# A change to a kernel

A Trainium2 kernel in raw Bass. Each change is traced through the code before it is run; then its result is given, and at the end why.

## The inputs

From the reference program:

~~~python
kernel_name = 'mk_adj_preln_d1_adj_r2_0b76ef'
_drawn_inputs = setup_inputs
def setup_inputs(seed: int=0):
    np.random.seed(seed)
    _w = jnp.asarray
    def _rec_inputs():
        import jax
        import jax.numpy as jnp
        _gk = jax.random.key(seed)
        x = -0.0005207 + 1.001 * jax.random.normal(jax.random.fold_in(_gk, 1), (4096, 128), jnp.float32)
        _w = (1.0 + jnp.arange(4096, dtype=jnp.float32)) ** (-0.5)
        _w = _w / _w.mean()
        _pij = jnp.clip(0.00195312 * _w[:, None] * _w[None, :], 0.0, 1.0)
        _a = jax.random.uniform(jax.random.fold_in(_gk, 2), (4096, 4096)) < _pij
        adj = _a.astype(jnp.int32)
        return (x, adj)
    x, adj = _rec_inputs()
    def _L0_gnn_setup():
        import jax, jax.numpy as jnp
        import numpy as np
        N, IN_DIM, OUT_DIM = (4096, 128, 128)
        NEG_INF = -1000000000.0
        key = jax.random.key(seed)
        k1, k2, k3, k4 = jax.random.split(key, 4)
        X = jax.random.normal(k1, (N, IN_DIM), dtype=jnp.float32)
        A = jax.random.randint(k2, (N, N), 0, 2).astype(jnp.int32)
        W_fc = jax.random.normal(k3, (IN_DIM, OUT_DIM), dtype=jnp.float32) * (1.0 / np.sqrt(IN_DIM))
        b_fc = jnp.zeros((OUT_DIM,), dtype=jnp.float32)
        w_att = jax.random.normal(k4, (2 * OUT_DIM,), dtype=jnp.float32) * (1.0 / np.sqrt(2 * OUT_DIM))
        b_att = jnp.zeros((), dtype=jnp.float32)
        return {'X': X, 'A': A, 'W_fc': W_fc, 'b_fc': b_fc, 'w_att': w_att, 'b_att': b_att}
    _L0_gnn_all = _L0_gnn_setup()
    _L0_gnn_in = {k: v for k, v in _L0_gnn_all.items() if k in ('W_fc', 'b_fc', 'w_att', 'b_att')}
    del _L0_gnn_all
    return {'x': x, 'adj': adj, 'L0_gnn_W_fc': _L0_gnn_in['W_fc'], 'L0_gnn_b_fc': _L0_gnn_in['b_fc'], 'L0_gnn_w_att': _L0_gnn_in['w_att'], 'L0_gnn_b_att': _L0_gnn_in['b_att']}
def setup_inputs(seed=0):
    import zlib
    import numpy as np
    out = dict(_drawn_inputs(seed))
    spreads = {'L0_gnn_b_fc': (0.0, 0.1)}
    factors = {}
    for name, (base, spread) in spreads.items():
        noise = np.random.default_rng([zlib.crc32(name.encode()), seed]).standard_normal(out[name].shape)
        drawn = base * np.exp(spread * noise) if base else spread * noise
        out[name] = jnp.asarray(drawn.astype(out[name].dtype))
    for name, factor in factors.items():
        out[name] = (out[name] * factor).astype(out[name].dtype)
    return out
~~~

## The kernel

This version passes the check below. Parts that the changes do not touch are left out, as marked.

~~~python
from contextlib import ExitStack
import concourse.bass as bass
from concourse import mybir
P = 128
BLOCK = 512
ALU = mybir.AluOpType
ACT = mybir.ActivationFunctionType
BF16 = mybir.dt.bfloat16
F32 = mybir.dt.float32
F32R = mybir.dt.float32r
I32 = mybir.dt.int32
AX_X = mybir.AxisListType.X
# ... lines 13 to 16 left out
MAX_SPREAD = 60.0
LOWEST_SCORE = -9.0e8
# ... lines 19 to 38 stand in the diff
    PER = BLOCK // P
# ... lines 40 to 78 stand in the diff
        relu_T = sb("relu_T", [P, 2, PER * D], F32)
        weighted = sb("weighted", [P, 2, PER * D], F32)
# ... lines 81 to 87 stand in the diff
        w_T = w_T_and_a[:, 0:D]
        a_cols = w_T_and_a[:, D:D + 2]
# ... lines 90 to 93 left out
        lines = sb("lines", [P, 3 * D + 1], F32)
        b_row = lines[:, 0:D]
        a_row = lines[:, D:3 * D].rearrange("p (c d) -> p c d", c=2)
        b_att_col = lines[:, 3 * D:3 * D + 1]
        ident = sb("ident", [P, P], F32)
        ones_row = sb("ones_row", [1, P], F32)
        mean_wide = sb("mean_wide", [P, P], F32)
        mean_H = sb("mean_H", [P, D], F32)
        stats = sb("stats", [P, T, 6], F32)
        neg_mean = sb("neg_mean", [P, T], F32)
# ... lines 104 to 116 left out
        den = sb("den", [P, T], F32)
# ... lines 118 to 121 left out
        ab_prod = a_wide[:]
        b_logits = sb("b_logits", [P, 2], F32)
# ... lines 124 to 134 stand in the diff
        gen_sums_T = sums[:, 0, 0:P]
        gen_neg_max = sb("gen_neg_max", [P, 1], F32)
        gen_sum = sb("gen_sum", [P, 1], F32)
        gen_inv_sum = sb("gen_inv_sum", [P, 1], F32)
        d_scratch = nc.dram_tensor("d_scratch", [P, T], F32)
        bank = ctx.enter_context(nc.psum_tensor("bank", [P, 8, BLOCK], F32))
        ps_v = bank[:, 0, 0:2 * D]
        ps_lines = bank[:, 1, 0:3 * D + 1]
        ps_turned = bank[:, TURN_BANK, :]
        ps_features = bank[:, FEATURE_BANK, :]
        ps_mean = bank[:, MEAN_BANK, 0:P]
        ps_mean_H = bank[:, MEAN_BANK, P:2 * P]
# ... lines 147 to 153 left out
        first_landed = [sem(f"first_landed{i}") for i in range(2)]
        pair_landed = [sem(f"pair_landed{c}") for c in range(RING)]
        next_to_last_landed = sem("next_to_last_landed")
        last_landed = [sem(f"last_landed{i}") for i in range(4)]
        cleared = sem("cleared")
        half_steep_ready = sem("half_steep_ready")
        ones_ready = sem("ones_ready")
        constants_ready = sem("constants_ready")
        a_wide_ready = sem("a_wide_ready")
        v_in_psum = sem("v_in_psum")
        vector_chain = sem("vector_chain")
        means_ready = sem("means_ready")
        relu_ready = sem("relu_ready")
# ... lines 167 to 172 left out
        w_parts_ready = sem("w_parts_ready")
# ... lines 174 to 178 left out
        high_ready = sem("high_ready")
        low_ready = sem("low_ready")
        masks_ready = sem("masks_ready")
        shares_ready = sem("shares_ready")
# ... lines 183 to 188 stand in the diff
        last_results_ready = sem("last_results_ready")
        row_sum_ready = sem("row_sum_ready")
        mean_in_psum = sem("mean_in_psum")
        mean_wide_ready = sem("mean_wide_ready")
        mean_H_in_psum = sem("mean_H_in_psum")
        mean_H_ready = sem("mean_H_ready")
# ... lines 195 to 218 left out
        def unit_landed(engine, n):
            pair = n // 2
            if pair == 0:
                engine.wait_ge(first_landed[n], 16)
            elif n == LAST - 1:
                engine.wait_ge(next_to_last_landed, 16)
# ... lines 225 to 240 stand in the diff
            def load_x(k):
                tiles = slice(*STAGES[k])
# ... lines 243 to 266 stand in the diff
            for m in range(1, PER, 2):
                row = T - PER + m
                sp.wait_ge(last_results_ready, m + 1)
                sp.dma_start(out_v[:, row, :], x_sb[:, row, :]).then_inc(out_stored, 16)
            sp.wait_ge(path_chosen, 1)
            general = sp.value_load(flag[0:1, 0:1], min_val=0, max_val=1)
            with sp.If(general != 0):
                sp.wait_ge(gen_d_ready, 1)
                sp.dma_start(d_scratch.ap(), d_logit[:]).then_inc(gen_d_stored, 16)
                sp.wait_ge(gen_d_stored, 16)
                sp.dma_start(gen_d, d_scratch.ap().rearrange("p t -> (p t)").partition_broadcast(P)).then_inc(gen_d_landed, 16)
                sp.wait_ge(out_stored, 16 * (LAST_GROUP + PER))
                with sp.Fori(0, T) as s:
                    sp.wait_ge(gen_tile_free, s + 1)
                    sp.dma_start(gen_adj, adj_v[:, bass.ds(s, 1), :].rearrange("p o j -> p (o j)")).then_inc(gen_rows_landed, 16)
                    sp.dma_start(gen_x[:], x_v[:, bass.ds(s, 1), :].rearrange("p o d -> p (o d)")).then_inc(gen_rows_landed, 16)
                    sp.wait_ge(gen_result_ready, s + 1)
                    sp.dma_start(out_v[:, bass.ds(s, 1), :].rearrange("p o d -> p (o d)"), gen_x[:]).then_inc(gen_out_stored, 16)
                    sp.wait_ge(gen_out_stored, s * 16 + 16)
                    sp.sem_inc(gen_tile_free, 1)
            sp.end_ifs()
        @block.gpsimd
        def _(pool):
            nc.gpsimd.memset(ident[:], 0.0).then_inc(cleared, 1)
            nc.gpsimd.memset(ones_row[:], 1.0).then_inc(ones_ready, 1)
            pool.wait_ge(cleared, 1)
            nc.gpsimd.affine_select(out=ident[:], in_=ident[:], compare_op=ALU.not_equal, fill=1.0, base=0,
                                    pattern=[[-1, P]], channel_multiplier=1).then_inc(constants_ready, 1)
            nc.gpsimd.memset(half_steep[:], -0.5 * STEEP).then_inc(half_steep_ready, 1)
            pool.wait_ge(w_T_and_a_landed, 16)
            nc.gpsimd.tensor_copy(a_wide[:], a_cols.unsqueeze(2).to_broadcast([P, 2, P])).then_inc(a_wide_ready, 1)
            pool.wait_ge(neg_min_ready, 1)
            nc.gpsimd.partition_all_reduce(neg_min_all[:], neg_min[:], P, RMAX).then_inc(neg_min_all_ready, 1)
        @block.scalar
        def _(act):
            act.dma_start(w_T_and_a[:], w_fc_t_and_a).then_inc(w_T_and_a_landed, 16)
            act.dma_start(line[:], b_a_b_att.unsqueeze(0)).then_inc(line_landed, 16)
            act.dma_start(w_sb[:], w_fc).then_inc(w_landed, 16)
            def take_turned(c):
                act.wait_ge(turned, c + 1)
                if c >= 2:
                    act.wait_ge(features_in_psum, c - 1)
                nc.scalar.copy(relu_T[:, c % 2, :], ps_turned).then_inc(relu_T_ready, 1)
            def weigh(u):
                t0, t1 = SPLITS[u]
                act.wait_ge(features_in_psum, t0 // PER + 1)
                if u >= 2:
                    act.wait_ge(low_ready, u - 1)
                for t in range(t0, t1):
                    at = slice((t - t0) * D, (t - t0 + 1) * D)
                    of = slice(t % PER * D, (t % PER + 1) * D)
                    last = nc.scalar.activation(weighted[:, u % 2, at], ps_features[:, of], ACT.Copy, scale=w_over_std[:, t:t + 1])
                last.then_inc(weighted_ready, 1)
            def take_high(u):
                t0, t1 = SPLITS[u]
                act.wait_ge(high_bits_ready, u + 1)
                nc.scalar.copy(features[:, t0:t1, 0, 0:D],
                               high_bits[:, u % 2, 0:(t1 - t0) * D].bitcast(F32).rearrange("p (t d) -> p t d", d=D)).then_inc(high_ready, 1)
            def relu_tiles(t0, t1):
                for t in range(t0, t1):
                    nc.scalar.activation(relu[:, t, :], x_sb[:, t, :], ACT.Relu, bias=neg_mean[:, t:t + 1]).then_inc(relu_ready, 1)
            def row_weights_of(k):
# ... lines 329 to 334 stand in the diff
            nc.scalar.copy(v_rows[:].rearrange("p c d -> p (c d)"), ps_v).then_inc(v_rows_ready, 1)
            take_turned(0)
            relu_tiles(4, 8)
            act.wait_ge(lines_in_psum, 1)
            nc.scalar.copy(lines[:], ps_lines).then_inc(lines_ready, 1)
# ... lines 340 to 359 left out
            take_high(4)
            weigh(5)
# ... lines 362 to 394 stand in the diff
                act.dma_start(out_v[:, row, :], x_sb[:, row, :]).then_inc(out_stored, 16)
            act.wait_ge(out_stored, 16 * (LAST_GROUP + PER))
            act.wait_ge(path_chosen, 1)
            general = act.value_load(flag[0:1, 0:1], min_val=0, max_val=1)
            with act.If(general != 0):
                with act.Fori(0, T) as s:
# ... lines 401 to 403 left out
                    for k in range(CHUNKS):
# ... lines 405 to 407 left out
                        nc.scalar.copy(weighted[:, k % 2, :], ps_transposed[k % 2]).then_inc(gen_probs_T_ready, 1)
                    act.wait_ge(gen_products, s * CHUNKS + CHUNKS)
                    nc.scalar.copy(gen_sums_T, ps_gen_sums).then_inc(gen_sums_T_ready, 1)
            act.end_ifs()
        @block.vector
        def _(dve):
            chain = [0]
            def link(ins):
                chain[0] += 1
# ... lines 417 to 438 stand in the diff
                if t in (STAGES[1][0], STAGES[2][0], STAGES[3][0]):
                    dve.wait_ge(x_landed[STAGE_OF[t]], 16)
# ... lines 441 to 447 left out
            def sum_of_halves(k):
                tiles = slice(*SPANS[k])
                return nc.vector.tensor_tensor(neg_mean[:, tiles], stats[:, tiles, 4], stats[:, tiles, 1], ALU.add)
            def negative_mean(k):
                tiles = slice(*SPANS[k])
                return nc.vector.tensor_scalar(neg_mean[:, tiles], neg_mean[:, tiles], -0.5, None, ALU.mult)
            def deviations(k, between):
                tiles = slice(*SPANS[k])
                def step(ins, i):
# ... lines 457 to 486 left out
            def scores(k, last_dot=None):
                tiles = slice(*STAGES[k])
# ... lines 489 to 491 left out
            def row_weights(k):
                tiles = slice(*STAGES[k])
# ... lines 494 to 499 left out
            def split(u):
                t0, t1 = SPLITS[u]
                cols = (t1 - t0) * D
                dve.wait_ge(weighted_ready, u + 1)
                if u >= 2:
                    dve.wait_ge(high_ready, u - 1)
                nc.vector.tensor_scalar(high_bits[:, u % 2, 0:cols], weighted[:, u % 2, 0:cols].bitcast(I32), HIGH_BITS, None,
                                        ALU.bitwise_and).then_inc(high_bits_ready, 1)
                dve.wait_ge(high_bits_ready, u + 1)
# ... lines 509 to 522 stand in the diff
                link(nc.vector.tensor_scalar(inv_den[:, rows], den[:, rows], TINY, None, ALU.max))
                link(nc.vector.reciprocal(inv_den[:, rows], inv_den[:, rows]))
            def add_sums(g, tiles):
                r0, width = GROUPS[g]
                for part in range(2):
# ... lines 528 to 534 stand in the diff
                        link(last)
                    else:
                        last.then_inc(sums_read, 1)
            def add_means(g, tiles, done):
                r0, width = GROUPS[g]
                if g < LAST_GROUP:
                    dve.wait_ge(sums_read, g + 1)
                for b in tiles:
                    row = r0 + b
                    last = nc.vector.scalar_tensor_tensor(out=x_sb[:, row, :], in0=mean_H[:], scalar=is_empty[:, row:row + 1],
                                                          in1=x_sb[:, row, :], op0=ALU.mult, op1=ALU.add)
                    if done is last_results_ready or b == width - 1:
                        last.then_inc(done, 1)
# ... lines 548 to 587 left out
            link(last)
            link(sum_of_halves(2))
# ... lines 590 to 662 stand in the diff
                    link(nc.vector.tensor_tensor(fits[:, 1:2], b_logits[:, 0:1], b_logits[:, 1:2], ALU.add))
# ... lines 664 to 666 left out
                    link(nc.vector.tensor_tensor(fits[:, 1:2], fits[:, 1:2], v_square[:], ALU.add))
# ... lines 668 to 685 stand in the diff
            dve.wait_ge(path_chosen, 1)
            general = dve.value_load(flag[0:1, 0:1], min_val=0, max_val=1)
            with dve.If(general != 0):
                dve.wait_ge(last_results_ready, PER)
                nc.vector.tensor_scalar(d_logit[:], d_raw[:], b_logits[:, 1:2], None, ALU.add).then_inc(gen_d_ready, 1)
# ... lines 691 to 726 left out
        def _(pe):
# ... lines 728 to 733 left out
            nc.tensor.matmul(ps_lines, ones_row[:], line[:], start=True, stop=True).then_inc(lines_in_psum, 1)
            def turn(c):
                pe.wait_ge(relu_ready, PER * c + PER)
                if c == 0:
                    pe.wait_ge(constants_ready, 1)
                else:
                    pe.wait_ge(relu_T_ready, c)
                for q in range(PER):
                    last = nc.tensor.transpose(ps_turned[:, q * P:(q + 1) * P], relu[:, PER * c + q, :], ident[:])
                last.then_inc(turned, 1)
            def features_of(c):
                pe.wait_ge(relu_T_ready, c + 1)
                if c == 0:
                    pe.wait_ge(w_landed, 16)
                else:
                    pe.wait_ge(weighted_ready, split_of(PER * c - 1) + 1)
                for q in range(PER):
                    last = nc.tensor.matmul(ps_features[:, q * D:(q + 1) * D], relu_T[:, c % 2, q * P:(q + 1) * P], w_sb[:],
                                            start=True, stop=True)
                last.then_inc(features_in_psum, 1)
            def masks_of(n):
# ... lines 755 to 795 stand in the diff
                if local_of(n) == 0:
# ... lines 797 to 808 left out
            turn(1)
# ... lines 810 to 837 stand in the diff
            with pe.If(general != 0):
# ... lines 839 to 860 left out
def kernel(x, adj, L0_gnn_W_fc, L0_gnn_b_fc, L0_gnn_w_att, L0_gnn_b_att):
# ... lines 862 to 868 left out
    tiles = n // P
    adj_t = adj.reshape(P, tiles, P, tiles).transpose(3, 2, 1, 0).reshape(tiles, P, n)
    parts = {}
    for g, (r0, width) in enumerate(GROUPS):
        step = 4 if width == 4 else 2
# ... lines 874 to 882 left out
    ins = [nc.dram_tensor(k, v.shape, mybir.dt.from_np(v.dtype), kind="ExternalInput").ap() for k, v in arrays.items()]
# ... lines 884 to 886 left out
~~~

## The check

Each version is built for the chip and then run in the instruction-level simulator with its race detector on. The run must end, and the outputs must be finite and agree with the reference within bounds. A version can fail by a data race, a semaphore race, a deadlock, NaN or inf, wrong values, a read of memory that it has not written, or a refusal by the build. The simulator fills memory that was never written with NaN and refuses most reads of bytes that still belong to an earlier tile. The race detector takes semaphore waits and drains, with what follows from them, as order. Queue order serves between TensorE's matmuls and transposes, except in the row-tile case below; on another engine it does not order a compute instruction's write after an earlier compute instruction's read, whatever the distance. It also counts as data races, when nothing orders them, two engines on one PSUM bank and 32-partition quadrant, reads included; two matmuls from different row tiles of one tiling mode into one bank and quadrant; and two Pool instructions in which different Q7 cores both read or both write the same 16 partitions, the cores being counted from each operand's start partition. A wait on an engine's compute instruction covers its earlier compute instructions. Most reads of SBUF or PSUM bytes last written under another tensor's name are refused, padding included.

## Change 1, to the kernel above

~~~diff
--- before.py
+++ after.py
@@ -19,20 +19,34 @@
 HALF_NORM = 5.7
 HIGH_BITS = -4096
 STEEP = 1000.0
-GROUPS = [(0, 6), (6, 7), (13, 8), (21, 7), (28, 4)]
-BANKS = [[0, 1, 2, 3, 4, 5], [6, 0, 1, 2, 3, 4, 5], [6, 0, 1, 2, 3, 4, 5, 7], [6, 0, 1, 2, 3, 4, 5], [4, 5, 6, 7]]
-ORDERS = [range(6), range(7), range(8), range(7), (3, 2, 0, 1)]
+GROUPS = [(0, 6), (6, 6), (12, 8), (20, 8), (28, 4)]
+BANKS = [[0, 1, 2, 3, 4, 5], [0, 1, 2, 3, 4, 5], [6, 7, 0, 1, 2, 3, 4, 5], [0, 1, 2, 3, 6, 7, 4, 5], [0, 1, 2, 3]]
+PLACES = [0, 6, 0, 8]
+SEGMENTS = [(0, 0, 16), (1, 0, 16), (0, 16, 32), (1, 16, 32), (2, 0, 32), (3, 0, 32), (4, 0, 32)]
+COPIED = [0, 1, 4, 5]
+ADDED = [2, 3]
 TURN_BANK, FEATURE_BANK, MEAN_BANK = 6, 7, 7
 RING = 4
-MASKS = 4
+RING_COLS = 24 * BLOCK
+MASK_COLS = 20 * BLOCK
 STAGES = [(0, 4), (4, 8), (8, 16), (16, 32)]
 SPANS = [(0, 8), (8, 16), (16, 32)]
-def units_of(tiles):
+def units_of():
     out = []
-    for g, (_, width) in enumerate(GROUPS):
-        step = 4 if width == 4 else 2
-        out += [(g, t, step) for t in range(0, tiles, step)]
+    for s, (g, t0, t1) in enumerate(SEGMENTS):
+        step = 4 if GROUPS[g][1] == 4 else 2
+        out += [(s, g, t, step) for t in range(t0, t1, step)]
     return out
+def places_of(widths, cols):
+    begins, before = [], []
+    at = 0
+    for n, width in enumerate(widths):
+        at = 0 if at + width > cols else at
+        over = [m for m in range(n) if begins[m] < at + width and at < begins[m] + widths[m]]
+        begins.append(at)
+        before.append(over[-1] if over else None)
+        at += width
+    return begins, before
 def gnn_kernel(nc, x, adj_0, adj_1, adj_2, adj_3, adj_4, adj, w_fc, w_fc_t_and_a, b_a_b_att, out):
     N, D = x.shape
     T = N // P
@@ -40,39 +54,43 @@
     CHUNKS = T // PER
     STAGE_OF = [next(k for k, (t0, t1) in enumerate(STAGES) if t0 <= t < t1) for t in range(T)]
     adj_g = [adj_0, adj_1, adj_2, adj_3, adj_4]
-    UNITS = units_of(T)
-    FIRST = [min(n for n, u in enumerate(UNITS) if u[0] == g) for g in range(len(GROUPS))]
-    COUNT = [sum(u[0] == g for u in UNITS) for g in range(len(GROUPS))]
+    UNITS = units_of()
+    FIRST = [min(n for n, u in enumerate(UNITS) if u[0] == s) for s in range(len(SEGMENTS))]
+    COUNT = [sum(u[0] == s for u in UNITS) for s in range(len(SEGMENTS))]
+    WIDTH = [GROUPS[g][1] for g, _, _ in SEGMENTS]
+    COLS = [step * GROUPS[g][1] * P for _, g, _, step in UNITS]
+    MASK_AT, MASK_BEFORE = places_of(COLS, MASK_COLS)
+    PAIR_AT, PAIR_BEFORE = places_of([2 * c for c in COLS[::2]], RING_COLS)
     LAST = len(UNITS) - 1
     LAST_PAIR = LAST // 2
     LAST_GROUP = len(GROUPS) - 1
+    LAST_SEGMENT = len(SEGMENTS) - 1
     SPLITS = [(0, 1), (1, 2), (2, 4)] + [(t, t + PER) for t in range(PER, T, PER)]
     assert D == P and all(c % 4 == 0 for c in COUNT)
     WIDE = 2 * (D + 1)
     def split_of(t):
         return next(i for i, (t0, t1) in enumerate(SPLITS) if t0 <= t < t1)
     SHARE = 512
-    SHARED = [n for n, u in enumerate(UNITS) if 20 <= n < LAST and n - FIRST[u[0]] >= 4]
+    SHARED = [n for n, u in enumerate(UNITS) if 20 <= n < LAST and (u[0] in (3, 4) or n - FIRST[u[0]] >= 4)]
     def shared_before(n):
         return sum(m < n for m in SHARED)
-    def tiles_before(g):
-        return GROUPS[g][0]
+    def sums_before(s):
+        return sum(WIDTH[:s])
     def local_of(n):
         return n - FIRST[UNITS[n][0]]
     def closes(n):
-        return UNITS[n][0] < LAST_GROUP and local_of(n) >= COUNT[UNITS[n][0]] - 2
-    def copies_before(g, b):
-        for before in range(g - 1, -1, -1):
-            if BANKS[g][b] in BANKS[before]:
-                return tiles_before(before) + BANKS[before].index(BANKS[g][b]) + 1
-        return 0
+        return UNITS[n][0] < LAST_SEGMENT and local_of(n) >= COUNT[UNITS[n][0]] - 2
+    def copied_before(s):
+        return sum(WIDTH[r] for r in COPIED if r < s)
+    def added_before(s):
+        return sum(WIDTH[r] for r in ADDED if r < s)
     with ExitStack() as ctx:
         def sb(name, shape, dt):
             return ctx.enter_context(nc.sbuf_tensor(name, shape, dt))
         def sem(name):
             return ctx.enter_context(nc.semaphore(name))
-        ring = sb("ring", [P, RING, 8 * BLOCK], I32)
-        mask = sb("mask", [P, MASKS, 4 * BLOCK], F32R)
+        ring = sb("ring", [P, RING_COLS], I32)
+        mask = sb("mask", [P, MASK_COLS], F32R)
         x_sb = sb("x_sb", [P, T, D], F32)
         relu = sb("relu", [P, T, D], F32)
         features = sb("features", [P, T, 2, D + 1], F32R)
@@ -81,7 +99,7 @@
         high_bits = sb("high_bits", [P, 2, PER * D], I32)
         row_sum = weighted[:, 0, :].rearrange("p (t d) -> p t d", t=PER)
         ones_over_n = weighted[:, 1, 0:P]
-        sums = sb("sums", [P, 8, WIDE], F32)
+        sums = sb("sums", [P, 16, WIDE], F32)
         half_steep = sb("half_steep", [P, 1], F32)
         w_sb = sb("w_sb", [P, D], F32)
         w_T_and_a = sb("w_T_and_a", [P, D + 2], F32)
@@ -124,11 +142,10 @@
         v_square = sb("v_square", [P, 1], F32)
         fits = sb("fits", [P, 2], F32)
         flag = sb("flag", [P, 1], I32)
-        wide = ring[:].rearrange("p r n -> p (r n)")[:, 0:4 * N].rearrange("p (b j) -> p b j", j=N)
-        gen_adj = wide[:, 0, :]
-        gen_d = wide[:, 1, :].bitcast(F32)
-        gen_score = wide[:, 2, :].bitcast(F32)
-        gen_prob = wide[:, 3, :].bitcast(F32)
+        gen_adj = ring[:, 0:N]
+        gen_d = ring[:, N:2 * N].bitcast(F32)
+        gen_score = ring[:, 2 * N:3 * N].bitcast(F32)
+        gen_prob = x_sb[:].rearrange("p t d -> p (t d)")
         d_logit = sb("d_logit", [P, T], F32)
         s_logit = sb("s_logit", [P, T], F32)
         gen_x = mean_wide
@@ -183,6 +200,7 @@
         last_masks_ready = sem("last_masks_ready")
         sums_done = sem("sums_done")
         sums_copied = sem("sums_copied")
+        sums_added = sem("sums_added")
         units_done = sem("units_done")
         sums_read = sem("sums_read")
         results_ready = sem("results_ready")
@@ -225,16 +243,18 @@
             else:
                 engine.wait_ge(pair_landed[pair % RING], 16 * (pair // RING + (pair % RING > 0)))
         def mask_free(engine, n):
-            before = n - MASKS
+            before = MASK_BEFORE[n]
+            if before is None:
+                return
             if closes(before):
-                engine.wait_ge(sums_done, tiles_before(UNITS[before][0] + 1))
+                engine.wait_ge(sums_done, sums_before(UNITS[before][0] + 1))
             else:
                 engine.wait_ge(units_done, sum(not closes(m) for m in range(before + 1)))
         block = ctx.enter_context(nc.Block())
         @block.sync
         def _(sp):
             def slot_free(pair):
-                after = 2 * (pair - RING) + 2
+                after = 2 * PAIR_BEFORE[pair] + 2
                 sp.wait_ge(masks_ready, after)
                 if shared_before(after) > 0:
                     sp.wait_ge(shares_ready, shared_before(after))
@@ -243,24 +263,25 @@
                 sp.dma_start(x_sb[:, tiles, :], x_v[:, tiles, :]).then_inc(x_landed[k], 16)
             load_x(0)
             load_x(1)
-            first = 2 * GROUPS[0][1] * P
             for i in range(2):
-                half = slice(i * first, (i + 1) * first)
-                sp.dma_start(ring[:, 0, half], adj_g[0][0][:, half]).then_inc(first_landed[i], 16)
+                half = slice(i * COLS[0], (i + 1) * COLS[0])
+                sp.dma_start(ring[:, half], adj_g[0][0][:, half]).then_inc(first_landed[i], 16)
             load_x(2)
             for pair in range(1, LAST_PAIR):
-                g, t0, step = UNITS[2 * pair]
-                cols = 2 * step * GROUPS[g][1] * P
-                if pair >= RING:
+                _, g, t0, step = UNITS[2 * pair]
+                begin, cols = PAIR_AT[pair], 2 * COLS[2 * pair]
+                if PAIR_BEFORE[pair] is not None:
                     slot_free(pair)
-                sp.dma_start(ring[:, pair % RING, 0:cols], adj_g[g][t0 // (2 * step)]).then_inc(pair_landed[pair % RING], 16)
+                sp.dma_start(ring[:, begin:begin + cols], adj_g[g][t0 // (2 * step)]).then_inc(pair_landed[pair % RING], 16)
                 if pair == 1:
                     load_x(3)
             slot_free(LAST_PAIR)
-            sp.dma_start(ring[:, LAST_PAIR % RING, 0:4 * BLOCK], adj_g[LAST_GROUP][3][:, 0:4 * BLOCK]).then_inc(next_to_last_landed, 16)
+            begin = PAIR_AT[LAST_PAIR]
+            sp.dma_start(ring[:, begin:begin + 4 * BLOCK], adj_g[LAST_GROUP][3][:, 0:4 * BLOCK]).then_inc(next_to_last_landed, 16)
             for i in range(PER):
                 cols = slice((PER + i) * BLOCK, (PER + i + 1) * BLOCK)
-                sp.dma_start(ring[:, LAST_PAIR % RING, cols], adj_g[LAST_GROUP][3][:, cols]).then_inc(last_landed[i], 16)
+                to = slice(begin + cols.start, begin + cols.stop)
+                sp.dma_start(ring[:, to], adj_g[LAST_GROUP][3][:, cols]).then_inc(last_landed[i], 16)
             for g, (r0, width) in enumerate(GROUPS[:LAST_GROUP]):
                 sp.wait_ge(results_ready, g + 1)
                 sp.dma_start(out_v[:, r0:r0 + width, :], x_sb[:, r0:r0 + width, :]).then_inc(out_stored, 16)
@@ -329,6 +350,17 @@
                 tiles = slice(*STAGES[k])
                 act.wait_ge(d_ready, k + 1)
                 nc.scalar.activation(w_j[:, tiles], d_raw[:, tiles], ACT.Exp, bias=minus_bound[:]).then_inc(w_ready, 1)
+            def share(n):
+                begin, cols = PAIR_AT[n // 2] + n % 2 * COLS[n], COLS[n]
+                unit_landed(act, n)
+                mask_free(act, n)
+                nc.scalar.activation(mask[:, MASK_AT[n] + cols - SHARE:MASK_AT[n] + cols], ring[:, begin + cols - SHARE:begin + cols],
+                                     ACT.Sigmoid, bias=half_steep[:], scale=STEEP).then_inc(shares_ready, 1)
+            def copy_sums(s):
+                g = SEGMENTS[s][0]
+                for b in range(WIDTH[s]):
+                    act.wait_ge(sums_done, sums_before(s) + b + 1)
+                    nc.scalar.copy(sums[:, PLACES[g] + b, :], bank[:, BANKS[g][b], 0:WIDE]).then_inc(sums_copied, 1)
             act.wait_ge(means_ready, 1)
             relu_tiles(0, 4)
             act.wait_ge(v_in_psum, 1)
@@ -362,33 +394,27 @@
             take_high(5)
             act.wait_ge(means_ready, 3)
             relu_tiles(16, 32)
+            copy_sums(0)
             take_turned(4)
             row_weights_of(3)
             act.wait_ge(w_over_std_ready, 4)
-            for u in range(6, 10):
+            weigh(6)
+            take_turned(5)
+            take_high(6)
+            copy_sums(1)
+            for u in range(7, 10):
                 weigh(u)
                 if u < 9:
                     take_turned(u - 1)
                 take_high(u)
-            def share(n):
-                g, _, step = UNITS[n]
-                cols = step * GROUPS[g][1] * P
-                end = (n % 2 + 1) * cols
-                unit_landed(act, n)
-                mask_free(act, n)
-                nc.scalar.activation(mask[:, n % MASKS, cols - SHARE:cols], ring[:, n // 2 % RING, end - SHARE:end], ACT.Sigmoid,
-                                     bias=half_steep[:], scale=STEEP).then_inc(shares_ready, 1)
             act.wait_ge(half_steep_ready, 1)
-            for g, (r0, width) in enumerate(GROUPS):
+            for s in range(2, LAST_SEGMENT + 1):
                 for n in SHARED:
-                    if UNITS[n][0] == g:
+                    if UNITS[n][0] == s:
                         share(n)
-                if g < LAST_GROUP:
-                    if g > 0:
-                        act.wait_ge(sums_read, g)
-                    for b in range(width):
-                        act.wait_ge(sums_done, r0 + b + 1)
-                        nc.scalar.copy(sums[:, b, :], bank[:, BANKS[g][b], 0:WIDE]).then_inc(sums_copied, 1)
+                if s in COPIED:
+                    act.wait_ge(sums_read, 2)
+                    copy_sums(s)
             for m in range(0, PER, 2):
                 row = T - PER + m
                 act.wait_ge(last_results_ready, m + 1)
@@ -417,22 +443,19 @@
                 ins.then_inc(vector_chain, 1)
                 dve.wait_ge(vector_chain, chain[0])
             def mask_unit(n):
-                g, _, step = UNITS[n]
-                cols = step * GROUPS[g][1] * P
-                begin = n % 2 * cols
+                begin, cols = PAIR_AT[n // 2] + n % 2 * COLS[n], COLS[n]
                 if n in SHARED:
                     cols -= SHARE
                 unit_landed(dve, n)
-                if n >= MASKS:
-                    mask_free(dve, n)
-                nc.vector.tensor_scalar(mask[:, n % MASKS, 0:cols], ring[:, n // 2 % RING, begin:begin + cols], 0.0, None,
+                mask_free(dve, n)
+                nc.vector.tensor_scalar(mask[:, MASK_AT[n]:MASK_AT[n] + cols], ring[:, begin:begin + cols], 0.0, None,
                                         ALU.is_gt).then_inc(masks_ready, 1)
             def first_mask(i):
                 half = GROUPS[0][1] * P
                 cols = slice(i * half, (i + 1) * half)
                 if i == 0:
                     unit_landed(dve, 0)
-                last = nc.vector.tensor_scalar(mask[:, 0, cols], ring[:, 0, cols], 0.0, None, ALU.is_gt)
+                last = nc.vector.tensor_scalar(mask[:, cols], ring[:, cols], 0.0, None, ALU.is_gt)
                 if i == 1:
                     last.then_inc(masks_ready, 1)
             def stats_of(t):
@@ -509,14 +532,27 @@
                 nc.vector.tensor_tensor(features[:, t0:t1, 1, 0:D], weighted[:, u % 2, 0:cols].rearrange("p (t d) -> p t d", d=D),
                                         high_bits[:, u % 2, 0:cols].bitcast(F32).rearrange("p (t d) -> p t d", d=D),
                                         ALU.subtract).then_inc(low_ready, 1)
+            FINAL = {g: s for s, (g, _, _) in enumerate(SEGMENTS)}
+            def add_halves(s):
+                g = SEGMENTS[s][0]
+                for b in range(WIDTH[s]):
+                    dve.wait_ge(sums_done, sums_before(s) + b + 1)
+                    dve.wait_ge(sums_copied, copied_before(g) + b + 1)
+                    here = sums[:, PLACES[g] + b, :]
+                    nc.vector.tensor_tensor(here, here, bank[:, BANKS[g][b], 0:WIDE], ALU.add).then_inc(sums_added, 1)
             def inverse_of(g):
                 r0, width = GROUPS[g]
                 rows = slice(r0, r0 + width)
                 if g < LAST_GROUP:
-                    dve.wait_ge(sums_copied, r0 + width)
-                    link(nc.vector.tensor_tensor(den[:, rows], sums[:, 0:width, D], sums[:, 0:width, WIDE - 1], ALU.add))
+                    s = FINAL[g]
+                    if s in ADDED:
+                        dve.wait_ge(sums_added, added_before(s + 1))
+                    else:
+                        dve.wait_ge(sums_copied, copied_before(s + 1))
+                    at = slice(PLACES[g], PLACES[g] + width)
+                    link(nc.vector.tensor_tensor(den[:, rows], sums[:, at, D], sums[:, at, WIDE - 1], ALU.add))
                 else:
-                    dve.wait_ge(sums_done, T)
+                    dve.wait_ge(sums_done, sums_before(LAST_SEGMENT + 1))
                     parts = bank[:, BANKS[g][0]:BANKS[g][0] + width, D:WIDE:D + 1]
                     link(nc.vector.tensor_reduce(den[:, rows], parts, AX_X, ALU.add))
                 nc.vector.tensor_scalar(is_empty[:, rows], den[:, rows], 0.0, None, ALU.is_equal)
@@ -528,7 +564,7 @@
                     of = slice(part * (D + 1), part * (D + 1) + D)
                     for b in tiles:
                         row = r0 + b
-                        source = sums[:, b, of] if g < LAST_GROUP else bank[:, BANKS[g][b], of]
+                        source = sums[:, PLACES[g] + b, of] if g < LAST_GROUP else bank[:, BANKS[g][b], of]
                         last = nc.vector.scalar_tensor_tensor(out=x_sb[:, row, :], in0=source, scalar=inv_den[:, row:row + 1],
                                                               in1=x_sb[:, row, :], op0=ALU.mult, op1=ALU.add)
                     if part == 0 or tiles[-1] < width - 1 or g == LAST_GROUP:
@@ -590,73 +626,81 @@
             negative_mean(2).then_inc(means_ready, 1)
             split(5)
             mask_unit(6)
+            mask_unit(7)
             deviations(2, between_2)
             for t in range(28, 32):
                 last = dot_of(t)
             scores(3, last)
-            mask_unit(7)
+            mask_unit(8)
             row_weights(3)
-            mask_unit(8)
+            mask_unit(9)
             split(6)
-            mask_unit(9)
+            for n in range(10, 16):
+                mask_unit(n)
             split(7)
-            mask_unit(10)
+            mask_unit(16)
+            mask_unit(17)
             split(8)
-            mask_unit(11)
+            mask_unit(18)
+            mask_unit(19)
             split(9)
-            for n in range(12, LAST):
+            for n in range(20, LAST):
                 mask_unit(n)
-                if n in range(18, 26):
+                if n in range(20, 28):
                     for i in range(PER):
-                        t = (n - 18) * PER + i
-                        if n == 18:
+                        t = (n - 20) * PER + i
+                        if n == 20:
                             last = nc.vector.tensor_scalar(row_sum[:, i, :], relu[:, t, :], rstd[:, t:t + 1], None, ALU.mult)
                         else:
                             last = nc.vector.scalar_tensor_tensor(out=row_sum[:, i, :], in0=relu[:, t, :], scalar=rstd[:, t:t + 1],
                                                                   in1=row_sum[:, i, :], op0=ALU.mult, op1=ALU.add)
                     link(last)
                 if n == 25:
+                    add_halves(2)
+                if n == 27:
                     nc.vector.memset(ones_over_n, 1.0 / N)
                     link(nc.vector.tensor_tensor(row_sum[:, 0:2, :], row_sum[:, 0:2, :], row_sum[:, 2:4, :], ALU.add))
                     nc.vector.tensor_tensor(row_sum[:, 0, :], row_sum[:, 0, :], row_sum[:, 1, :], ALU.add).then_inc(row_sum_ready, 1)
-                if n == 26:
-                    inverse_of(0)
-                if n in (27, 28, 29):
-                    add_sums(0, range(2 * (n - 27), 2 * (n - 26)))
-                if n == 31:
+                if n == 30:
                     dve.wait_ge(mean_in_psum, 1)
                     nc.vector.tensor_copy(mean_wide[:], ps_mean).then_inc(mean_wide_ready, 1)
-                if n == 35:
+                if n == 31:
                     dve.wait_ge(mean_H_in_psum, 1)
                     nc.vector.tensor_copy(mean_H[:], ps_mean_H).then_inc(mean_H_ready, 1)
                     dve.wait_ge(mean_H_ready, 1)
-                if n in range(36, 36 + CHUNKS):
-                    rows = x_sb[:, (n - 36) * PER:(n - 35) * PER, :]
+                if n == 33:
+                    add_halves(3)
+                if n == 35:
+                    inverse_of(0)
+                if n in (35, 36, 37):
+                    add_sums(0, range(2 * (n - 35), 2 * (n - 34)))
+                if n == 38:
+                    inverse_of(1)
+                if n in (38, 39, 40):
+                    add_sums(1, range(2 * (n - 38), 2 * (n - 37)))
+                if n in range(40, 40 + CHUNKS):
+                    rows = x_sb[:, (n - 40) * PER:(n - 39) * PER, :]
                     nc.vector.tensor_tensor(rows, rows, b_row.unsqueeze(1).to_broadcast([P, PER, D]), ALU.add)
-                if n == 44:
-                    inverse_of(1)
-                if n in (44, 45, 46, 47):
-                    add_sums(1, range(2 * (n - 44), min(2 * (n - 43), 7)))
-                if n in (41, 42):
-                    add_means(0, range(3 * (n - 41), 3 * (n - 40)), results_ready)
-                if n in (49, 50):
-                    add_means(1, [range(0, 4), range(4, 7)][n - 49], results_ready)
-                if n == 52:
+                if n in (42, 43):
+                    add_means(0, range(3 * (n - 42), 3 * (n - 41)), results_ready)
+                if n in (44, 45):
+                    add_means(1, range(3 * (n - 44), 3 * (n - 43)), results_ready)
+                if n == 51:
                     inverse_of(2)
-                if n in (52, 53, 54, 55):
-                    add_sums(2, range(2 * (n - 52), 2 * (n - 51)))
-                if n in (56, 57):
-                    add_means(2, range(4 * (n - 56), 4 * (n - 55)), results_ready)
-                if n == 58:
+                if n in (51, 52, 53, 54):
+                    add_sums(2, range(2 * (n - 51), 2 * (n - 50)))
+                if n in (55, 56):
+                    add_means(2, range(4 * (n - 55), 4 * (n - 54)), results_ready)
+                if n == 57:
                     nc.vector.tensor_reduce(neg_min[:], d_raw[:], AX_X, ALU.min, negate=True).then_inc(neg_min_ready, 1)
                     for i in range(2):
                         last = nc.vector.tensor_tensor(ab_prod[:, i, :], a_row[:, i, :], b_row, ALU.mult)
                     link(last)
                     link(nc.vector.tensor_reduce(b_logits[:], ab_prod, AX_X, ALU.add))
-                if n == 59:
+                if n == 58:
                     link(nc.vector.tensor_tensor(product[:], v_rows[:, 0, :], v_rows[:, 0, :], ALU.mult))
                     link(nc.vector.tensor_reduce(v_square[:], product[:], AX_X, ALU.add))
-                if n == 61:
+                if n == 60:
                     dve.wait_ge(neg_min_all_ready, 1)
                     link(nc.vector.tensor_scalar(fits[:, 0:1], neg_min_all[:], minus_bound[:], MAX_SPREAD,
                                                  ALU.subtract, ALU.is_le))
@@ -668,18 +712,20 @@
                     link(nc.vector.scalar_tensor_tensor(out=fits[:, 0:1], in0=fits[:, 1:2], scalar=LOWEST_SCORE,
                                                         in1=fits[:, 0:1], op0=ALU.is_ge, op1=ALU.mult))
                     nc.vector.tensor_scalar(flag[:], fits[:, 0:1], 0.0, None, ALU.is_equal).then_inc(path_chosen, 1)
-                if n == 67:
+                if n == 66:
                     inverse_of(3)
-                if n in (67, 68, 69, 70):
-                    add_sums(3, range(2 * (n - 67), min(2 * (n - 66), 7)))
+                if n in (66, 67, 68, 69):
+                    add_sums(3, range(2 * (n - 66), 2 * (n - 65)))
+                if n in (69, 70):
+                    add_means(3, range(4 * (n - 69), 4 * (n - 68)), results_ready)
             mask_free(dve, LAST)
             for i in range(PER):
                 cols = slice(i * BLOCK, (i + 1) * BLOCK)
                 dve.wait_ge(last_landed[i], 16)
                 far = slice((PER + i) * BLOCK, (PER + i + 1) * BLOCK)
-                nc.vector.tensor_scalar(mask[:, LAST % MASKS, cols], ring[:, LAST_PAIR % RING, far], 0.0, None,
+                nc.vector.tensor_scalar(mask[:, MASK_AT[LAST] + cols.start:MASK_AT[LAST] + cols.stop],
+                                        ring[:, PAIR_AT[LAST_PAIR] + far.start:PAIR_AT[LAST_PAIR] + far.stop], 0.0, None,
                                         ALU.is_gt).then_inc(last_masks_ready, 1)
-            add_means(3, range(7), results_ready)
             inverse_of(LAST_GROUP)
             add_sums(LAST_GROUP, range(4))
             add_means(LAST_GROUP, range(4), last_results_ready)
@@ -755,41 +801,51 @@
                 pe.wait_ge(masks_ready, n + 1)
                 if n in SHARED:
                     pe.wait_ge(shares_ready, shared_before(n + 1))
+            def bank_free(s, b):
+                of = BANKS[SEGMENTS[s][0]][b]
+                before = [r for r in range(s) if of in BANKS[SEGMENTS[r][0]]]
+                if before:
+                    r = before[-1]
+                    after = BANKS[SEGMENTS[r][0]].index(of) + 1
+                    if r in COPIED:
+                        pe.wait_ge(sums_copied, copied_before(r) + after)
+                    else:
+                        pe.wait_ge(sums_added, added_before(r) + after)
+                elif of == MEAN_BANK:
+                    pe.wait_ge(mean_H_ready, 1)
             def sum_of(n, i, b):
-                g, t0, _ = UNITS[n]
-                width = GROUPS[g][1]
+                s, g, t0, _ = UNITS[n]
                 t = t0 + i
-                if t == 0 and copies_before(g, b) > 0:
-                    pe.wait_ge(sums_copied, copies_before(g, b))
-                if t == 0 and g == 2 and BANKS[g][b] == MEAN_BANK:
-                    pe.wait_ge(mean_H_ready, 1)
-                at = (i * width + b) * P
-                last = nc.tensor.matmul(bank[:, BANKS[g][b], 0:WIDE], mask[:, n % MASKS, at:at + P],
-                                        features[:, t, :, :].rearrange("p h d -> p (h d)"), start=(t == 0), stop=(t == T - 1))
-                if t == T - 1:
+                if t == SEGMENTS[s][1]:
+                    bank_free(s, b)
+                at = MASK_AT[n] + (i * GROUPS[g][1] + b) * P
+                last = nc.tensor.matmul(bank[:, BANKS[g][b], 0:WIDE], mask[:, at:at + P],
+                                        features[:, t, :, :].rearrange("p h d -> p (h d)"),
+                                        start=(t == SEGMENTS[s][1]), stop=(t == SEGMENTS[s][2] - 1))
+                if t == SEGMENTS[s][2] - 1:
                     last.then_inc(sums_done, 1)
                 return last
+            def features_ready(t):
+                u = split_of(t)
+                pe.wait_ge(w_parts_ready, STAGE_OF[t] + 1)
+                pe.wait_ge(high_ready, u + 1)
+                pe.wait_ge(low_ready, u + 1)
             def by_tiles(n):
-                g, t0, step = UNITS[n]
+                s, g, t0, step = UNITS[n]
                 masks_of(n)
                 for i in range(step):
-                    if g == 0 and t0 + i in [s[0] for s in SPLITS]:
-                        u = split_of(t0 + i)
-                        pe.wait_ge(w_parts_ready, STAGE_OF[t0 + i] + 1)
-                        pe.wait_ge(high_ready, u + 1)
-                        pe.wait_ge(low_ready, u + 1)
-                    for b in ORDERS[g]:
+                    if s in (0, 2) and t0 + i in [u[0] for u in SPLITS]:
+                        features_ready(t0 + i)
+                    for b in range(WIDTH[s]):
                         last = sum_of(n, i, b)
                 last.then_inc(units_done, 1)
             def by_rows(n):
-                g, t0, step = UNITS[n]
+                s, g, t0, step = UNITS[n]
                 masks_of(n)
                 masks_of(n + 1)
-                if g == 0:
-                    u = split_of(t0)
-                    pe.wait_ge(high_ready, u + 1)
-                    pe.wait_ge(low_ready, u + 1)
-                for b in ORDERS[g]:
+                if s in (0, 2):
+                    features_ready(t0)
+                for b in range(WIDTH[s]):
                     for m in (n, n + 1):
                         for i in range(step):
                             last = sum_of(m, i, b)
@@ -810,28 +866,40 @@
             pe.wait_ge(v_rows_ready, 1)
             pe.wait_ge(lines_ready, 1)
             for n in range(0, LAST - 1, 2):
-                g = UNITS[n][0]
-                local = n - FIRST[g]
-                if g == 0 and n > 0:
+                s = UNITS[n][0]
+                local = local_of(n)
+                if s == 0 and n > 0:
                     next_features(n // 2)
-                if (local == 0 and g > 0) or (local == COUNT[g] - 2 and g < LAST_GROUP):
+                if n == 30:
+                    pe.wait_ge(mean_wide_ready, 1)
+                    nc.tensor.matmul(ps_mean_H, mean_wide[:], w_sb[:], start=True, stop=True).then_inc(mean_H_in_psum, 1)
+                if (local == 0 and s > 0) or (local == COUNT[s] - 2 and s < LAST_SEGMENT):
                     by_rows(n)
                 else:
                     by_tiles(n)
                     if n == 0:
                         next_features(0)
                     by_tiles(n + 1)
-                if n == 26:
+                if n == 12:
+                    turn(4)
+                    features_of(4)
+                    turn(5)
+                if n == 14:
+                    features_of(5)
+                    turn(6)
+                if n == 16:
+                    features_of(6)
+                    turn(7)
+                if n == 18:
+                    features_of(7)
+                if n == 28:
                     pe.wait_ge(row_sum_ready, 1)
                     pe.wait_ge(weighted_ready, len(SPLITS))
                     nc.tensor.matmul(ps_mean, row_sum[:, 0, :], ones_over_n, start=True, stop=True).then_inc(mean_in_psum, 1)
-                if n == 30:
-                    pe.wait_ge(mean_wide_ready, 1)
-                    nc.tensor.matmul(ps_mean_H, mean_wide[:], w_sb[:], start=True, stop=True).then_inc(mean_H_in_psum, 1)
             by_tiles(LAST - 1)
             for i in range(PER):
                 pe.wait_ge(last_masks_ready, i + 1)
-                for b in ORDERS[LAST_GROUP]:
+                for b in range(WIDTH[LAST_SEGMENT]):
                     sum_of(LAST, i, b)
             pe.wait_ge(path_chosen, 1)
             general = pe.value_load(flag[0:1, 0:1], min_val=0, max_val=1)
~~~

### Trace

Step 1. Inventory, in diff order.
- Constants: `GROUPS` widths become 6, 6, 8, 8, 4 and `BANKS` changes; `PLACES`, `SEGMENTS`, `COPIED` and `ADDED` are new; flat `RING_COLS` and `MASK_COLS`; `places_of`.
- Builder tables: `UNITS` carries a segment; `MASK_AT`, `MASK_BEFORE`, `PAIR_AT`, `PAIR_BEFORE`; `SHARED`, `closes`, `copied_before`, `added_before`.
- Buffers: `ring` [P, 12288], `mask` [P, 10240], `sums` with 16 places; `gen_prob` moves onto `x_sb`; new semaphore `sums_added`.
- `mask_free`, `slot_free` and the SP loads use the tables.
- ACT: `share` and `copy_sums`; `copy_sums(0)` before `take_turned(4)`, `copy_sums(1)` after `take_high(6)`.
- DVE: flat mask addresses, `add_halves`, `inverse_of`, `add_sums`, and a new order of masks, splits and epilogues.
- PE: `bank_free`, `sum_of`, `features_ready`, the explicit turns and features at n == 12, 14, 16, 18, and moved mean matmuls.

Step 2. Unit numbers. Segments 0 to 3 have 16 tiles with step 2, so 8 units each: n 0–7, 8–15, 16–23, 24–31. Segments 4 and 5 have 16 each: 32–47, 48–63. Segment 6 has 8: 64–71. `LAST` is 71 and `LAST_PAIR` 35. Every count divides by 4, so the assert holds.

Step 3. Mask places. Units of 1536 columns sit at 0, 1536, 3072, 4608, 6144, 7680. Unit 6 would end at 10752 > 10240, so it goes to 0 and `MASK_BEFORE[6]` = 0. Does the change of width at n = 32 miss an owner? Unit 32 covers 3072–5120, over 26 and 27, giving 27. Unit 35 at 0–2048 is over 30 and 31, giving 31. Unit 39 at 8192–10240 gives 34. `over[-1]` is the newest owner, and PE works in order.

Step 4. Ring places. Pairs 0–15 take 3072 columns each, four places. Pair 16 takes 0–4096 over pairs 12 and 13, giving 13; pair 18 gives 15; pair 19 gives 16; pair 35 gives 32. Could two DMAs share `pair_landed[pair % RING]` in flight? Pair 16 starts only after `masks_ready` 28, by which time pair 12 was awaited; pair 19 waits for pair 16, later than pair 15. The increments stay apart. DMA completion has no queue order, but these waits do not lean on it.

Step 5. DVE order near the middle, from the printed lines: `split(5)`, `mask_unit(6)`, `mask_unit(7)`, `scores(3, last)`, `mask_unit(8)`, `row_weights(3)`, `mask_unit(9)`, `split(6)`, then `for n in range(10, 16): mask_unit(n)`. Mask 9 waits for unit 3, which is in segment 0. So DVE reaches `split(6)` with `masks_ready` at 10.

Step 6. What does `split(6)` need? `dve.wait_ge(weighted_ready, u + 1)` asks for 7. The increments come from `weigh(u)`, one each, so `weigh(6)` must finish. `SPLITS[6]` is (16, 20), so `weigh(6)` has `act.wait_ge(features_in_psum, t0 // PER + 1)`, that is 5, which is `features_of(4)`.

Step 7. What stands before `weigh(6)` on ACT? `relu_tiles(16, 32)`, `copy_sums(0)`, `take_turned(4)`, `row_weights_of(3)`, and a wait for `w_over_std_ready` 4. `copy_sums(0)` waits for `sums_done` 1 to 6, the close of segment 0 by units 6 and 7. Their masks exist, so that can be met. `take_turned(4)` then waits for `turned` 5.

Step 8. Where does PE issue `features_of(4)`? The printed site is
`if n == 12:` / `turn(4)` / `features_of(4)` / `turn(5)`,
after `by_tiles(n)` and `by_tiles(n + 1)` of the same trip. Unit 12 is local 4 of segment 1, hence the tile path. `masks_of(12)` has `pe.wait_ge(masks_ready, n + 1)`, which is 13. In fact PE stops earlier: the n = 10 trip needs 11, while only 10 masks exist.

Step 9. Can `masks_ready` pass 10? `mask_unit(10)` stands behind `split(6)` on DVE, and a wait on that queue holds what follows. The cycle is: DVE `split(6)` waits for ACT `weigh(6)`; ACT waits for `turn(4)` and `features_of(4)`; PE has these behind units 10 to 13; those need masks 10 to 13, behind `split(6)`.

Step 10. Could the left-out body of `next_features` break the cycle? It is called for n = 0, 2, 4, 6 only, since the guard is `s == 0`; the last call precedes `by_rows(6)`. Suppose it held `turn(4)` early. `features_of(4)` still needs `relu_T_ready` 5, from `take_turned(4)`, which follows `copy_sums(0)` on ACT, which needs `by_rows(6)` finished. A `features_of(4)` inside any of those calls would therefore block PE before segment 0 closes. So chunk 4 cannot be projected before n = 12 under either reading.

Step 11. Are the earlier parts sound enough to reach this point? Segment 1 begins with `by_rows(8)`. `bank_free(1, b)` finds segment 0 and waits for `sums_copied` b + 1, given by `copy_sums(0)` into places 0–5. Masks 8 and 9 exist, so units 8 and 9 run on tiles 0–3, whose features were awaited in segment 0. ACT's bank reads follow `sums_done`, and PE's restart follows the copy, so no bank conflict appears there. SP meanwhile waits for `masks_ready` or ends its issuable loads.

Step 12. Remaining places, briefly. `PLACES` puts groups 0 and 1 at 0–5 and 6–11, group 2 back at 0–7 and group 3 at 8–15. `act.wait_ge(sums_read, 2)` stands ahead of `copy_sums(4)`. `add_halves` has one PSUM input and one SBUF input, which the PSUM rule for VectorE permits. `gen_prob` on `x_sb` is used in the general branch, whose bodies are partly left out. All of this lies past the stall.

Step 13. Weighing. The cycle of steps 5 to 9 depends on no timing, since each link is a wait behind program order on one engine. Nothing printed before it races or reads unwritten bytes. The forecast is that DVE stops at `split(6)`, ACT at `take_turned(4)` (or `weigh(6)`) and PE at `masks_of(10)`, and the run does not end.

Verdict before the run: it deadlocks (chance of passing: 4 in 100).

### Result

The version deadlocked.

~~~text
DeadlockException: Deadlock detected!
simulate(): machine quiescent with 10 timeline(s) still parked — deadlock:
  Core 0: DVE waits for ACT, ACT waits for PE, PE waits for DVE.
  The program has branches, so an instruction said to be still to come may never run.
  Core 0: DVE is stuck at I-917 (TensorTensor, kernel.py:518): w_ready (Sem131) is 3 and must be >= 4. ACT I-340 (Activation, kernel.py:352) would add 1, but comes 2 instructions after I-337, where ACT is stuck.
  Core 0: ACT is stuck at I-337 (EventSemaphore, just before kernel.py:330): turned (Sem134) is 4 and must be >= 5. PE I-1825 (Matmult, kernel.py:788) would add 1, but comes 77 instructions after I-1738, where PE is stuck; 3 more instructions would add to it.
  Core 0: PE is stuck at I-1738 (EventSemaphore, just before kernel.py:822): masks_ready (Sem141) is 9 and must be >= 10. DVE I-924 (TensorScalarPtr, kernel.py:451) would add 1, but comes 5 instructions after I-917, where DVE is stuck; 61 more instructions would add to it.
  Core 0: SP is stuck at I-70 (DMACopy, kernel.py:275): masks_ready (Sem141) is 9 and must be >= 10. DVE I-924 (TensorScalarPtr, kernel.py:451) would add 1, but comes 5 instructions after I-917, where 
~~~

## Trying a fix

Steps 8 and 9 find the late `turn(4)`, but the first DVE wait in the cycle is an earlier one. DVE is in `row_weights(3)`: `w_ready` is 3 and needs 4. ACT would add it in `row_weights_of(3)`, behind `take_turned(4)`, which lacks `turned` 5. PE would add that in `turn(4)`, moved by the change to `if n == 12:`, but `by_rows(8)` needs `masks_ready` 10. Masks 0 to 8 give 9; `mask_unit(9)` stands behind `row_weights(3)`. The SP line of the message is cut. A repair has to issue `turn(4)` before `by_rows(8)`. After `by_rows(6)` is the place: `copy_sums(0)`, ahead of `take_turned(4)` on ACT, needs that close. `features_of(4)` and `turn(5)` move along, so `weigh(6)` and `split(6)` are served too.

~~~diff
--- before.py
+++ after.py
@@ -881,5 +881,5 @@
                         next_features(0)
                     by_tiles(n + 1)
-                if n == 12:
+                if n == 6:
                     turn(4)
                     features_of(4)
~~~

After `by_rows(6)`, PE waits only for ACT work that segment 0 already allows, so `row_weights(3)`, `mask_unit(9)` and `split(6)` follow. Banks 6 and 7 are free of sums until segment 4, and the later turns keep their waits. A hidden second fault is a real risk: `add_means(0)` at n == 42 rewrites `x_sb` rows that the bias add at n == 40 read, and the mask ring gives no covering wait between them. Chance of passing: 45 in 100.

The patched version failed with a data race.

~~~text
RaceCondition: Single-core race (core 0)
READ(x_sb) without proper synchronization with prior op WRITE(x_sb) which is DVE instruction #285, but this READ is only synchronized with DVE instructions through #284.
Prior Instruction I-1171 : DVE TensorScalarPtr wait:S[vector_chain]>=79 out=[dt.float32@x_sb_set+1280:[[4096, 128], [1, 128]]] in=[dt.float32@sums_set+2709:[[4128, 128], [1, 128]], dt.float32@inv_den_set+10:[[32, 128], [1, 1]], dt.float32@x_sb_set+1280:[[4096, 128], [1, 128]]] op0=AluOpType.mult reverse0=False op1=AluOpType.add reverse1=False apply_transpose=False is_tensor_scalar_addr=False is_scalar_tensor_tensor=True is_tensor_tensor_scan=False negate_second_output=False 
[cut]
~~~

### A second try, on top of the first

The deadlock is gone; the `x_sb` risk that it hid now shows. Offset 1280 is row 10, and `sums` offset 2709 is place 10, second half: `add_sums(1, ...)` at n == 40, tile 4, part 1. That last part gets no `link`, only `sums_read`, for which DVE waits first at n == 44. The reader is cut from the message; from the code it is the bias add at n == 42, over rows 8 to 11. The change moved group 1's sums ahead of the bias adds and `add_means` close behind them: `mask_unit(42)` waits for unit 37, which comes before all of these. The same slip stands at `add_means(0)` and `add_means(1)`, n == 42 to 45, against bias adds 40 to 42. A repair needs a wait after each; `link` on the bias add gives all of them.

~~~diff
--- before.py
+++ after.py
@@ -681,5 +681,5 @@
                 if n in range(40, 40 + CHUNKS):
                     rows = x_sb[:, (n - 40) * PER:(n - 39) * PER, :]
-                    nc.vector.tensor_tensor(rows, rows, b_row.unsqueeze(1).to_broadcast([P, PER, D]), ALU.add)
+                    link(nc.vector.tensor_tensor(rows, rows, b_row.unsqueeze(1).to_broadcast([P, PER, D]), ALU.add))
                 if n in (42, 43):
                     add_means(0, range(3 * (n - 42), 3 * (n - 41)), results_ready)
~~~

The link at n == 40 covers the writes of rows 10 and 11, which the same trip issued earlier, and the bias add of rows 0 to 3. The links at 41 and 42 cover rows 4 to 11 before `add_means` reaches them. `chain` counts itself, and DVE waits only for its own work, so no cycle arises. Later `add_means` calls follow `sums_read`, and the last group's follows the links of its `add_sums`. The remaining risk is a further fault past n == 42, such as in the left-out general branch. Chance of passing: 84 in 100.

The patched version passed the check.

The run confirms that both patches together pass; the patched version was not run on a chip. They cure the deadlock and the race. By the printed code, the links at n == 41 and 42 suffice, so "A repair needs a wait after each" is false. The link at 41 covers the writes of rows 10 and 11 and the bias adds of 40 and 41, and the link at 42 covers its own bias add before `add_means(1)`. The links at 40 and at 43 to 47 add more order than needed. "A repair has to issue `turn(4)` before `by_rows(8)`" is false too: DVE could instead make masks 9 to 13 ahead of `row_weights(3)`, since their places were last used by units 3 to 7 of segment 0, which PE can finish. That order was not run. `add_means(0)` already waits for `sums_read` 1 at n == 42; n == 44 awaits the second. PE gives up overlap of segment 1's start with `copy_sums(0)`.

## Why change 1 failed

Two rules decide. Each engine's stream blocks at an unmet wait, by the code, so the waits of DVE, ACT and PE must not close a ring. A chip would hang too; the Trainium skill's page on debugging hangs lists unsatisfiable semaphore waits as a cause. Before the change, segment 0's group covered all 32 tiles, so the guard of `next_features` let it run up to n == 14, likely with the later turns in its left-out body.

The second rule: the check does not take DVE's queue order as making a read see an earlier write, nor as putting a write after an earlier read; a wait does both. The check's text states the latter, and the message shows the former. The Trainium skill's VectorE page reports stale reads on the chip for consecutive ops, and none in its measurements once one DVE op stood between. Several ops stand between the write of row 10 and its read at n == 42, so the run does not show that a chip would read stale bytes there; the wait makes the order certain. Before the change, the bias adds ended at n == 43, ahead of group 1's sums at 44, which begin with links. `add_means(0)` at n == 41 and 42 was covered by the mask waits for units 37 and 38, against bias adds at 36 and 37.

The trace in hindsight. The reported cycle was missed; the one in steps 6, 7 and 9 is real but lies behind it, and the patched version lacks both.

False: step 5, "DVE reaches `split(6)` with `masks_ready` at 10": it stops at `row_weights(3)` with 9. Step 8, "only 10 masks exist": 9 do, and PE stops in the n = 8 trip, needing 10. Step 11, "Masks 8 and 9 exist, so units 8 and 9 run": mask 9 does not. Step 13, "DVE stops at `split(6)`" and "PE at `masks_of(10)`": `row_weights(3)` and `masks_of(9)`. Step 7 listed `take_turned(4)` before `row_weights_of(3)` without asking who waits for the latter.

Step 12 set the rest aside as past the stall and left out the `x_sb` rows, where the race lay.

To carry over. When a change reorders masks, weights and projections over several engine queues, follow each wait on every queue in order, including small steps such as `row_weights(3)`, and check that its producer does not stand behind a wait that needs this queue's later work. After one cycle is found, check the earlier waits on each queue for another. Then recheck in-place updates such as those of `x_sb`: when their trips or the mask ring move, a wait that covered them by chance may no longer do so.
